# A change to a kernel

A Trainium2 kernel in raw Bass. Each change is traced through the code before it is run; then its result is given, and at the end why.

## The inputs

From the reference program:

~~~python
kernel_name = 'mk_hybrid_d1_jaxref_r8_df8f7e'
~~~

The reference program's inputs, by name, type and shape:

~~~text
L0_attn_a_hidden_state: float32 [4, 512, 128]
L0_attn_a_Wq: float32 [128, 32]
L0_attn_a_bq: float32 [32]
L0_attn_a_Wk: float32 [128, 32]
L0_attn_a_bk: float32 [32]
L0_attn_a_Wv: float32 [128, 32]
L0_attn_a_bv: float32 [32]
L0_attn_a_Wg: float32 [128, 32]
L0_attn_a_bg: float32 [32]
L0_attn_a_Wo: float32 [32, 128]
L0_attn_a_bo: float32 [128]
L0_attn_b_in_proj_w: float32 [128, 512]
L0_attn_b_conv_w: float32 [256, 4]
L0_attn_b_conv_b: float32 [256]
L0_attn_b_x_proj_w: float32 [256, 40]
L0_attn_b_dt_proj_w: float32 [8, 256]
L0_attn_b_dt_proj_b: float32 [256]
L0_attn_b_A_log: float32 [256, 16]
L0_attn_b_D_skip: float32 [256]
L0_attn_b_out_proj_w: float32 [256, 128]
L0_ffn_Wqkv: float32 [6, 128, 3072]
L0_ffn_q_scale: float32 [6, 64]
L0_ffn_k_scale: float32 [6, 64]
L0_ffn_Wo: float32 [6, 1024, 128]
L0_ffn_ln_g: float32 [6, 128]
L0_ffn_ln_b: float32 [6, 128]
L0_ffn_W1: float32 [6, 128, 682]
L0_ffn_b1: float32 [6, 682]
L0_ffn_W2: float32 [6, 341, 128]
L0_ffn_b2: float32 [6, 128]
~~~

## The kernel

This version passes the check below. Parts that the changes do not touch are left out, as marked.

~~~python
import numpy as np
import concourse.bass as bass
from concourse import mybir
from contextlib import ExitStack
F32 = mybir.dt.float32
F32R = mybir.dt.float32r
BF16 = mybir.dt.bfloat16
I32 = mybir.dt.int32
ALU = mybir.AluOpType
ACT = mybir.ActivationFunctionType
AX = mybir.AxisListType
P = 128
B, T, D = 4, 512, 128
EPS = 1e-5
DEPTH, HEADS, DH, WIN = 6, 16, 64, 32
# ... lines 16 to 20 left out
TILES = T // P
# ... lines 22 to 27 left out
PHASE = DEPTH * B
# ... lines 29 to 38 left out
SHIFT = 2 * (CONV - 1)
# ... lines 40 to 46 left out
def wait(eng, sem, value):
    if isinstance(value, int) and value <= 0:
        return
    eng.wait_ge(sem, value)
def build(nc, a):
    ctx = ExitStack()
    with ctx:
        def sb(name, shape, dt=F32):
            return ctx.enter_context(nc.sbuf_tensor(name, shape, dt))
        def sem(name):
            return ctx.enter_context(nc.semaphore(name))
        xm = sb("x_main", [P, B, T])
        xpad = sb("x_ffn", [P, B, SHIFT + T])
        xf = xpad[:, :, SHIFT - 1:]
        ident = sb("ident", [P, P])
        center = sb("center", [P, P])
        mean = sb("mean", [P, P])
        onehot = sb("onehot", [P, 2, P], BF16)
        maskrow = sb("maskrow", [P, CH], BF16)
        eps_t = sb("eps_t", [P, 1])
        rsq_3kk = sb("rsq_3kk", [P, 2 * HEADS])
        CONSTS = ((ident, "ident"), (center, "center"), (mean, "mean"), (onehot, "onehot"), (maskrow, "maskrow"))
        ln_xc = sb("ln_xc", [P, T])
        hidden = sb("hidden", [P, 3, T])
        gelu = sb("gelu", [P, 2, T])
        ln_sq = hidden[:, 1, :]
# ... lines 73 to 78 stand in the diff
        s_ps = [psum[:, 4, :], psum[:, 5, :]]
        o_ps = [psum[:, 6, :], psum[:, 7, :]]
        consts = sem("consts")
        rot_in = sem("rot_in")
        zeroed = sem("zeroed")
        x_in = sem("x_in")
        x_tr = sem("x_tr")
        x_ready = sem("x_ready")
        lnc_mm, lnx_ev, lnv_mm, lnstd_done, ln_rs, ln_diag_done, ln_spread = (
            sem(n) for n in ("lnc_mm", "lnx_ev", "lnv_mm", "lnstd_done", "ln_rs", "ln_diag_done", "ln_spread"))
        out_tr, out_ev, out_st = sem("out_tr"), sem("out_ev"), sem("out_st")
        added = sem("added")
        wqkv_hi = sb("wqkv_hi", [P, 2, 3 * INNER], F32R)
        wqkv_lo = sb("wqkv_lo", [P, 2, 3 * INNER], F32R)
        wqkv_staged = sb("wqkv_staged", [P, 1, WQ])
        live = {}
        live["wo"] = sb("wo", [P, HP, D])
# ... lines 96 to 112 left out
            m["sq"] = fsb("squares", [P, 2, CH])
# ... lines 114 to 148 left out
            gb["sq"] = fsb("gla_state_q", [P, RING, T])
# ... lines 150 to 187 left out
        gs = {n: sem("g_" + n) for n in (
            "in", "zero", "proj_mm", "proj_ev", "spread_sel", "gather_sel", "vb_mm", "kv", "st", "sq", "sum_mm", "o_ev",
            "out_mm")}
        ms = {n: sem("m_" + n) for n in (
# ... lines 192 to 194 left out
        S = {n: sem(n) for n in (
            "xs_hi", "xs_lo", "wstaged", "whi_done", "wconv", "qkv_mm", "sq_done", "m_done", "red_done",
            "seed", "newton", "add_done", "rot_done", "v_ev", "vp0", "vp1", "vp2", "vp3", "pn_done", "oT_ev", "qkT_mm",
            "qkT_ev", "s_mm", "max_done", "sub_done", "den_sum", "exp1_done", "exp0_done", "den_done", "pT_mm", "pT_ev",
# ... lines 199 to 205 stand in the diff
            if c == 0:
                nc.tensor.wait_ge(S["xs_lo"], cnt(it, 1, u, 1))
# ... lines 208 to 216 left out
            nc.tensor.matmul(proj_ps[c % 2], xh, wh, start=True, stop=False)
            nc.tensor.matmul(proj_ps[c % 2], xh, wl, start=False, stop=False)
            nc.tensor.matmul(proj_ps[c % 2], xl, wh, start=False, stop=True).then_inc(S["qkv_mm"], 1)
# ... lines 220 to 302 left out
        def pe_center(e, out=o_ps[0]):
            nc.tensor.wait_ge(S["d1_ev"], cnt(e, 1, TILES))
            nc.tensor.matmul(out, center[:, :], xf[:, e % B, 0:T], start=True, stop=True).then_inc(S["d2_mm"], 1)
        def pe_var(e, out=o_ps[1]):
            nc.tensor.wait_ge(S["xc_ev"], 2 * (e + 1))
            nc.tensor.matmul(out, mean[:, :], ln_sq[:, :], start=True, stop=True).then_inc(S["d3_mm"], 1)
# ... lines 309 to 345 left out
        def pe_norm_center(b, out):
            nc.tensor.wait_ge(x_ready, 2 * B + b + 1)
            wait(nc.tensor, ln_done[2], b)
# ... lines 349 to 355 stand in the diff
                two, three = layer + (j + (u + 2) // TILES) // B, layer + (j + (u + 3) // TILES) // B
                added_ = cnt(it, 1, u)
                proj, nxt, prev = ahead or u + 2 < TILES, ahead or u + 1 < TILES, mlp or u > 0
# ... lines 359 to 365 stand in the diff
                    pe_wo(it, u - 1)
                if nxt:
# ... lines 368 to 371 left out
                    pe_center(it - 1)
                if mlp and u in (1, 2):
# ... lines 374 to 382 stand in the diff
                    pe_norm_center(0, proj_ps[0])
                if proj:
# ... lines 385 to 391 left out
                if norm and u == 2:
                    pe_norm_var(0, proj_ps[1])
# ... lines 394 to 396 left out
                if ahead or u + 3 < TILES:
# ... lines 398 to 428 left out
        def act_square(it, u, c):
            nc.scalar.wait_ge(S["qkv_mm"], cnt(it, NCH, u, c + 1))
            wait(nc.scalar, S["red_done"], cnt(it, QKC, u, c - 1))
            nc.scalar.activation(m["sq"][:, c % 2, :], proj_ps[c % 2], ACT.Square).then_inc(S["sq_done"], 1)
        def act_v(it, u, c):
# ... lines 434 to 437 left out
            nc.scalar.activation(
                m["v"][:, u % 2, :, 256 * c:256 * c + 256].rearrange("p a (i e) -> p i a e", e=DH),
                proj_ps[c % 2].rearrange("p (i a e) -> p i a e", a=2, e=DH), ACT.Copy).then_inc(S["v_ev"], 1)
# ... lines 441 to 456 left out
        def act_probs_t(it, u):
            for g in range(2):
                nc.scalar.wait_ge(S["pT_mm"], cnt(it, 2, u, g + 1))
                wait(nc.scalar, S["o_mm"], cnt(it, 2, u - 1, 2))
                nc.scalar.activation(m["pt"][:, 4 * g:4 * g + 4, :], tr_ps[g].rearrange("p (i q) -> p i q", i=4),
                                     ACT.Copy).then_inc(S["pT_ev"], 1)
        def act_exp_odd(it, u):
# ... lines 464 to 466 left out
            for hp in range(HP):
                last = nc.scalar.activation(m["p"][:, hp, 1, :], s_ps[1][:, 2 * WIN * hp:2 * WIN * (hp + 1)], ACT.Exp,
                                            bias=m["mx"][:, 1, hp:hp + 1],
                                            accum_out=m["den"][:, 1, hp:hp + 1])
            last.then_inc(S["exp1_done"], 1)
        def act_exp_even(it, u):
            nc.scalar.wait_ge(S["sub_done"], cnt(it, 1, u, 1))
            nc.scalar.activation(m["p"][:, :, 0, :], m["p"][:, :, 0, :], ACT.Exp)\
                .then_inc(S["exp0_done"], 1)
        def act_center(e, src=o_ps[0]):
            nc.scalar.wait_ge(S["d2_mm"], e + 1)
            wait(nc.scalar, S["xn1"], e)
            nc.scalar.activation(ln_xc[:, :], src, ACT.Copy).then_inc(S["xc_ev"], 1)
            wait(nc.scalar, S["d5_mm"], e)
# ... lines 481 to 494 stand in the diff
            nc.scalar.activation(ln_rstd[:, :], src, ACT.Ln, bias=eps_t[:, :]).then_inc(S["logv_done"], 1)
            nc.scalar.wait_ge(S["logv_done"], e + 1)
            nc.scalar.activation(ln_rstd[:, :], ln_rstd[:, :], ACT.Exp, scale=-0.5).then_inc(S["rstd_done"], 1)
        def act_gelu(e, j, src=o_ps[1]):
# ... lines 499 to 506 left out
            nc.scalar.activation(m["gl"][:n, j % 2, :], src[:n, :], ACT.Gelu,
                                 bias=m["vec"][:n, 5 + j:6 + j]).then_inc(S["gelu_done"], 1)
        def act_xs(it, u):
# ... lines 510 to 512 left out
            nc.scalar.activation(m["xh"][:, u % 2, :], xf[:, b, t * P:(t + 1) * P], ACT.Copy).then_inc(S["xs_hi"], 1)
        def act_weights(it):
            k = it + B
            nc.scalar.wait_ge(S["wstaged"], (k + 1) * 16)
            nc.scalar.activation(m["wh"][:, (k // 4) % 2, bass.ds((k % 4) * WQ, WQ)], m["wst"][:, 0, :], ACT.Copy)\
                .then_inc(S["whi_done"], 1)
        def act_body(layer, j, mlp, ahead, more, norm=False):
            it = layer * B + j
            for u in range(TILES):
# ... lines 522 to 529 stand in the diff
                    act_square(it, u + 2, 2)
                if nxt:
                    act_qk_t(it, u + 1, (2, 3))
                if proj:
                    act_square(it, u + 2, 3)
                if mlp and u == 0:
                    act_center(it - 1)
# ... lines 537 to 542 stand in the diff
                    act_rstd(it - 1)
                if u == 0 and more:
                    act_weights(it)
                if mlp and u == 2:
                    act_gelu(it - 1, 2)
                if mlp and u in (1, 2):
                    nc.scalar.preload_act_table_set("natural_log_exp_and_others")
                if proj:
                    act_v(it, u + 2, 1)
                if ahead or u + 3 < TILES:
                    act_square(it, u + 3, 0)
                if norm and u == 2:
                    act_norm_square(0, proj_ps[0])
# ... lines 556 to 563 stand in the diff
        def act_ffn(first):
            last = first + PHASE - 1
            act_xs(first, 0)
# ... lines 567 to 575 left out
            nc.scalar.preload_act_table_set("natural_log_exp_and_others")
# ... lines 577 to 594 left out
        V = nc.vector
# ... lines 596 to 619 left out
        def dve_rnorm(it, u):
            n = [0]
            def link(ins):
                n[0] += 1
                ins.then_inc(S["seed"], 1)
                if n[0] < SEED:
                    V.wait_ge(S["seed"], cnt(it, SEED, u, n[0]))
            ss, hs, y, t_ = m["ss"][:, :], m["hs"][:, :], m["ny"][:, :], m["nt"][:, :]
            V.wait_ge(S["red_done"], cnt(it, QKC, u, QKC))
            wait(V, S["newton"], cnt(it, STEPS, u))
# ... lines 630 to 646 left out
        def dve_den(it, u):
            V.wait_ge(S["exp0_done"], cnt(it, 1, u, 1))
            wait(V, S["den_done"], cnt(it, 1, u))
            V.tensor_reduce(m["den"][:, 0, :], m["p"][:, :, 0, :], AX.X, ALU.add).then_inc(S["den_sum"], 1)
# ... lines 651 to 656 left out
        def dve_wo(it, u, src=o_ps[0]):
# ... lines 658 to 661 left out
            V.tensor_tensor(high, src[64:128, 0:P], high, ALU.add).then_inc(S["d1_ev"], 1)
        def dve_norm(e):
# ... lines 664 to 669 left out
            V.tensor_scalar(m["xn"][:, :], m["xn"][:, :], m["vec"][:, 1:2], None, ALU.add).then_inc(S["xn2"], 1)
        def dve_hidden(e, j, src=o_ps[0]):
# ... lines 672 to 674 left out
            V.scalar_tensor_tensor(m["h"][:n, j, :], src[:n, :], m["vec"][:n, 2 + j:3 + j], m["gl"][:n, j % 2, :],
                                   ALU.add, ALU.mult).then_inc(S["hidden_done" if j == 2 else "h_done"], 1)
        def dve_down(e, src=o_ps[0]):
            V.wait_ge(S["d5_mm"], e + 1)
            V.wait_ge(S["d1_ev"], cnt(e, 1, TILES))
            for rows, x in stream(e % B):
                last_ = V.scalar_tensor_tensor(x, src[rows, :], m["vec"][rows, 8:9], x, ALU.add, ALU.add)
            last_.then_inc(S["stream"], 1)
        def dve_sum(b):
            V.wait_ge(S["stream"], PHASE + b + 1)
# ... lines 685 to 694 stand in the diff
                proj, nxt, prev = ahead or u + 2 < TILES, ahead or u + 1 < TILES, mlp or u > 0
# ... lines 696 to 703 stand in the diff
                    dve_wo(it, u - 1)
                if proj:
                    dve_rotate(layer, j, u + 2, (2, 3))
# ... lines 707 to 713 left out
                    dve_rnorm(it, u + 2)
                if mlp and u == 2:
# ... lines 716 to 725 stand in the diff
                    dve_tables(layer + 1, 0)
                if u == 2 and ahead and j == B - 1:
                    dve_tables(layer + 1, 1)
        def dve_weights(it):
# ... lines 730 to 733 left out
            V.tensor_scalar(hi, m["wst"][:, 0, :], 1.0, None, ALU.mult).then_inc(S["whi_done"], 1)
# ... lines 735 to 737 left out
        def dve_ffn(first):
            last, layer = first + PHASE - 1, first // B
# ... lines 740 to 760 left out
        G = nc.gpsimd
        def pool_newton(it, u):
            n = [0]
            def link(ins):
                n[0] += 1
                ins.then_inc(S["newton"], 1)
                G.wait_ge(S["newton"], cnt(it, STEPS, u, n[0]))
            y, t_ = m["ny"][:, :], m["nt"][:, :]
            G.wait_ge(S["seed"], cnt(it, SEED, u, SEED))
            wait(G, S["rot_done"], cnt(it, QKC, u - 1))
# ... lines 771 to 774 left out
        def pool_probs(it, u):
            G.wait_ge(S["den_done"], cnt(it, 1, u, 1))
            for par in range(2):
                p = m["p"][:, :, par, :]
                G.tensor_tensor(p, p, m["rden"][:, u % 2, par, :].unsqueeze(2).to_broadcast([P, HP, 2 * WIN]), ALU.mult).then_inc(S["pn_done"], 1)
        def pool_xs(it, u):
            t, b = u % TILES, (it + u // TILES) % B
            G.wait_ge(S["xs_hi"], cnt(it, 1, u, 1))
            G.tensor_tensor(m["xl"][:, u % 2, :], xf[:, b, t * P:(t + 1) * P], m["xh"][:, u % 2, :].bitcast(F32),
                            ALU.subtract).then_inc(S["xs_lo"], 1)
        def pool_weights(it):
            k = it + B
            at = bass.ds((k % 4) * WQ, WQ)
            G.wait_ge(S["whi_done"], k + 1)
            G.tensor_tensor(m["wl"][:, (k // 4) % 2, at], m["wst"][:, 0, :], m["wh"][:, (k // 4) % 2, at].bitcast(F32),
                            ALU.subtract).then_inc(S["wconv"], 1)
        def pool_rotate(it, u, norm, xs):
            qk = m["qk"][:, u % 2, :]
            wait(G, S["qkT_mm"], cnt(it, 4, u - 1))
            for c in range(QKC):
                G.wait_ge(S["m_done"], cnt(it, QKC, u, c + 1))
# ... lines 796 to 798 left out
                G.tensor_tensor(qk[:, c * CH:(c + 1) * CH].rearrange(half, a=2, e=DH // 2), cos, sin[:, :, ::-1, :], ALU.add)\
                    .then_inc(S["add_done"], 1)
                if norm and c == 0:
# ... lines 802 to 805 left out
            for c in range(QKC):
                G.wait_ge(S["add_done"], cnt(it, QKC, u, c + 1))
# ... lines 808 to 820 stand in the diff
            layer = first // B
            G.wait_ge(zeroed, 3)
# ... lines 823 to 827 left out
            for j in range(B):
                pool_body(layer, j, True, True)
            for l in range(layer + 1, layer + DEPTH - 1):
# ... lines 831 to 837 stand in the diff
            SP.wait_ge(S["v_ev"], cnt(it, 2, u, 2))
            wait(SP, S["o_mm"], (it * TILES + (u - 2)) * 2)
# ... lines 840 to 849 left out
        def sp_weights(k):
            wait(SP, S["wconv"], k)
            SP.dma_start(m["wst"][:, 0, :], a["Wqkv"][(k // 4) % DEPTH, :, bass.ds((k % 4) * WQ, WQ)])\
# ... lines 853 to 861 left out
        def sp_w1(layer):
            wait(SP, S["d4_mm"], 3 * B * layer)
            SP.dma_start(m["w1"][:, :], a["W1"][layer % DEPTH, :, :]).then_inc(S["w1_in"], 16)
# ... lines 865 to 919 left out
        def act_ln(stage):
            n = LN_ORDER[stage] * B
            for b in range(B):
# ... lines 923 to 927 left out
                else:
                    nc.scalar.activation(xf[:, b, 1:1 + T], psum[:, b, :], ACT.Copy).then_inc(lnx_ev, 1)
# ... lines 930 to 936 left out
        def dve_ln(stage):
            n = LN_ORDER[stage] * B
            def scale(b):
                V.wait_ge(ln_spread, n + b + 1)
                if stage % 2:
                    for rows, x in stream(b):
                        last = V.tensor_tensor(x, x, psum[rows, B + b, :], ALU.mult)
                    last.then_inc(ln_done[stage], 1)
                else:
                    V.tensor_tensor(xf[:, b, 1:1 + T], xf[:, b, 1:1 + T], psum[:, B + b, :], ALU.mult)\
                        .then_inc(ln_done[stage], 1)
            for b in range(B):
# ... lines 949 to 953 left out
                V.scalar_tensor_tensor(gelu[:, b % 2, :].rearrange("p (t q) -> p t q", t=TILES),
                                       ident[:, :].unsqueeze(1).to_broadcast([P, TILES, P]), float(P),
                                       ln_cols[:, 1, b, :].unsqueeze(2).to_broadcast([P, TILES, P]),
                                       ALU.mult, ALU.mult).then_inc(ln_diag_done, 1)
            scale(B - 2)
            scale(B - 1)
        def dve_add(stage):
            V.wait_ge(S["stream"], B + PHASE * stage)
# ... lines 962 to 969 left out
        def pe_gla():
            nc.tensor.wait_ge(gs["in"], 16 * len(GLA_IN))
            nc.tensor.wait_ge(ln_done[0], B)
# ... lines 973 to 981 left out
            def gather(v, r):
                nc.tensor.wait_ge(gs["sq"], v + 1)
# ... lines 984 to 1002 left out
            nc.tensor.matmul(s_ps[0], gb["zero"][:, :], gb["v"][:, :], start=False, stop=True).then_inc(gs["sum_mm"], 1)
# ... lines 1004 to 1009 left out
        def act_gla():
            nc.scalar.wait_ge(gs["in"], 16 * len(GLA_IN))
            banks = [proj_ps[0], proj_ps[1], tr_ps[0], tr_ps[1]]
            for j, (dst, func) in enumerate((("q", ACT.Identity), ("k", ACT.Sigmoid), ("g", ACT.Sigmoid),
                                             ("v", ACT.Identity))):
                nc.scalar.wait_ge(gs["proj_mm"], j + 1)
                nc.scalar.activation(gb[dst][:, :], banks[j], func, bias=gb["b"][:, j:j + 1]).then_inc(gs["proj_ev"], 1)
            def select(v, r, first=False):
                if not first:
                    nc.scalar.wait_ge(gs["vb_mm"], v - (RING - 1))
                nc.scalar.activation(gb["spread"][:, r, :, :],
                                     ident[:, :].rearrange("p (b v) -> p b v", v=GK)[:, :, bass.ds(v, 1)]
                                     .to_broadcast([P, B, GK]), ACT.Copy).then_inc(gs["spread_sel"], 1)
# ... lines 1023 to 1033 left out
            nc.scalar.activation(gb["o"][:, :], s_ps[0], ACT.Copy).then_inc(gs["o_ev"], 1)
        def dve_gla():
            V.memset(gb["zero"][:, :], 0.0).then_inc(gs["zero"], 1)
            V.wait_ge(gs["proj_ev"], 4)
            def one(v, r, first=False):
# ... lines 1039 to 1041 left out
                V.tensor_tensor(gla_kv[r], proj_ps[r % 2], gb["k"][:, :], ALU.mult).then_inc(gs["kv"], 1)
                V.wait_ge(gs["kv"], v + 1)
                if not first:
                    V.wait_ge(gs["sq"], v - (RING - 1))
# ... lines 1046 to 1056 left out
        def pool_gla():
            G.wait_ge(gs["proj_ev"], 4)
            def one(v, r, first=False):
                G.wait_ge(gs["st"], v + 1)
                if not first:
                    G.wait_ge(gs["sum_mm"], v - (RING - 1))
                G.tensor_tensor(gb["sq"][:, r, :], gb["st"][:, r, :], gb["q"][:, :], ALU.mult).then_inc(gs["sq"], 1)
# ... lines 1064 to 1071 left out
        front = (psum[:, 6, :], psum[:, 7, :])
# ... lines 1073 to 1076 left out
        def sp_mamba(sp):
            sp.wait_ge(S["qkT_mm"], cnt(PHASE, 4, 0))
            sp.wait_ge(S["rot_done"], cnt(PHASE, QKC, 0))
            sp.dma_start(mb["taps"][:], a["mb_taps"].to_broadcast([P, CONV, DIN])).then_inc(ms["in"], 16)
# ... lines 1081 to 1084 left out
        T_ = nc.tensor
        def mb_conv(b, j, taps):
            if 0 in taps:
                T_.wait_ge(ms["zero"], b + 1)
                T_.wait_ge(ln_done[2], b + 1)
            if 0 in taps and b > 0:
                T_.wait_ge(ms["delta"], 2 * b)
                if j == 1 and b > 1:
                    T_.wait_ge(x_ready, 3 * B + b - 1)
# ... lines 1094 to 1098 left out
        def mb_gate(b, j):
            T_.wait_ge(ms["u_ev"], 2 * b + j + 1)
            T_.matmul(front[j], mb["win"][:, DIN + P * j:DIN + P * j + P], xf[:, b, 1:1 + T], start=True, stop=True)\
                .then_inc(ms["z_mm"], 1)
        def mb_x_proj(b):
            T_.wait_ge(ms["u_ev"], 2 * b + 2)
            T_.wait_ge(ms["z_ev"], 2 * b + 1)
# ... lines 1106 to 1108 left out
        def mb_dt_proj(b, j):
            T_.wait_ge(ms["low"], b + 1)
            if j == 0:
                T_.wait_ge(ms["z_ev"], 2 * b + 2)
            else:
                T_.wait_ge(ms["rest"], b + 1)
            T_.matmul(dt_ps[j], mb["dtw"][:, P * j:P * j + P], mb["xdt"][:, :], start=True, stop=True)\
                .then_inc(ms["dt_mm"], 1)
        def mb_spread(s):
            b, n = divmod(s, NST)
            if n == 0:
                T_.wait_ge(ms["lo"], b + 1)
            if s >= 2:
                T_.wait_ge(ms["h"], 2 * s - 2)
            T_.matmul(mb_b[s % 2], mb["bc"][:, n, :], mb["parts"][:, b % 2, :], start=True, stop=True)\
                .then_inc(ms["b_mm"], 1)
            wait(T_, ms["c_ev"], s)
            T_.matmul(mb_c, mb["bc"][:, NST + n, :], mb["parts"][:, b % 2, :], start=True, stop=True)\
                .then_inc(ms["c_mm"], 1)
        def mb_skip(b):
            wait(T_, ms["yo"], 2 * b)
            for j in range(2):
                last = T_.matmul(mb_y[j], mb["skip"][:, j, :], mb["u"][:, j, :], start=True, stop=False)
            last.then_inc(ms["skip_mm"], 1)
        def mb_state_sum(s, j):
            T_.wait_ge(ms["hc"], 2 * s + j + 1)
            T_.matmul(mb_y[j], ident[:, :], mb["hc"][:, s % 2, j, :], start=False, stop=(s % NST == NST - 1))\
                .then_inc(ms["y_mm"], 1)
        def mb_out(b):
            T_.wait_ge(ms["yo"], 2 * b + 2)
            T_.wait_ge(ms["delta"], 2 * min(b + 2, B))
            for j in range(2):
                last = T_.matmul(out_ps, mb["wout"][:, j, :], mb["yo"][:, j, :], start=(j == 0), stop=(j == 1))
# ... lines 1142 to 1159 stand in the diff
            pe_tail_up(e, 1)
            mb_x_proj(0)
            pe_tail_up(e, 2)
# ... lines 1163 to 1168 stand in the diff
                b, n = divmod(s, NST)
                if n == 1:
                    mb_skip(b)
# ... lines 1172 to 1179 left out
                if b + 1 < B:
                    if n == 0 and b == 0:
                        T_.wait_ge(ms["delta"], 2)
# ... lines 1183 to 1197 stand in the diff
                        mb_gate(b + 1, 1)
                    if n == 6:
                        mb_x_proj(b + 1)
                    if n == 7:
                        mb_dt_proj(b + 1, 0)
                        mb_dt_proj(b + 1, 1)
            mb_state_sum(STEPS_M - 1, 0)
            mb_state_sum(STEPS_M - 1, 1)
            mb_out(B - 1)
        A_ = nc.scalar
        def mb_silu(b):
            A_.wait_ge(ms["conv_mm"], 2 * b + 2)
            wait(A_, ms["skip_mm"], b)
            wait(A_, ms["du"], 2 * b)
            for j in range(2):
                A_.activation(mb["u"][:, j, :], front[j], ACT.Silu, bias=mb["cols"][:, j, 0:1]).then_inc(ms["u_ev"], 1)
            wait(A_, ms["yo"], 2 * (b - 1))
            for j in range(2):
                A_.wait_ge(ms["z_mm"], 2 * b + j + 1)
                A_.activation(mb["zs"][:, b % 2, j, :], front[j], ACT.Silu).then_inc(ms["z_ev"], 1)
        def mb_first_part(b):
            A_.wait_ge(ms["xd_mm"], b + 1)
            wait(A_, ms["dt_mm"], 2 * b)
            A_.activation(mb["xdt"][:, :], front[0][0:RANK, :], ACT.Copy).then_inc(ms["low"], 1)
            wait(A_, ms["c_mm"], NST * (b - 1))
            A_.activation(mb["parts"][:, b % 2, :], front[0], ACT.Copy).then_inc(ms["hi"], 1)
        def mb_middle_part(b):
            A_.wait_ge(ms["rest"], b + 1)
            A_.activation(mb["parts"][64:P, b % 2, :], mb["rest"][64:P, :], ACT.Copy).then_inc(ms["mid"], 1)
        def mb_dt_exp(b, j):
            A_.wait_ge(ms["dt_mm"], 2 * b + j + 1)
            A_.activation(mb["rl"][:, j, :], dt_ps[j], ACT.Relu, bias=mb["b2"][:, j:j + 1]).then_inc(ms["relu"], 1)
            A_.activation(mb["ab"][:, j, :], dt_ps[j], ACT.Abs, bias=mb["b2"][:, j:j + 1]).then_inc(ms["abs"], 1)
            A_.wait_ge(ms["abs"], 2 * b + j + 1)
            wait(A_, ms["poly"], 2 * QUADS * b)
            A_.activation(mb["e"][:, j, :], mb["ab"][:, j, :], ACT.Exp, scale=-1.0).then_inc(ms["exp"], 1)
        def mb_quad(b, i, j):
            A_.wait_ge(ms["exp"], 2 * b + j + 1)
            if i > 0:
                A_.wait_ge(ms["poly"], 2 * QUADS * b + 2 * (i - 1) + j + 1)
            A_.activation(dt_ps[j], mb["e"][:, j, :], ACT.Square, bias=mb["quad"][:, i:i + 1]).then_inc(ms["quad"], 1)
        def mb_relu_back(b, j):
            A_.wait_ge(ms["relu"], 2 * b + j + 1)
            A_.wait_ge(ms["poly"], 2 * QUADS * b + 2 * (QUADS - 1) + j + 1)
            A_.activation(dt_ps[j], mb["rl"][:, j, :], ACT.Copy).then_inc(ms["quad"], 1)
        def mb_decay(s):
            b, n = divmod(s, NST)
            for j in range(2):
                if n == 0:
                    A_.wait_ge(ms["delta"], 2 * b + j + 1)
                if s >= 2:
                    A_.wait_ge(ms["h"], 2 * s + j - 3)
                A_.activation(mb["da"][:, s % 2, j, :], mb["dl"][:, b % 2, j, :], ACT.Exp,
                              scale=mb["a"][:, j, n:n + 1]).then_inc(ms["da"], 1)
            A_.wait_ge(ms["c_mm"], s + 1)
            wait(A_, ms["hc"], 2 * (s - 1))
# ... lines 1254 to 1262 stand in the diff
            mb_silu(0)
            act_gelu(e, 0, tail_ps[0][1])
# ... lines 1265 to 1267 left out
            A_.wait_ge(ms["cols"], 2 + QUADS)
            mb_middle_part(0)
            for j in range(2):
                mb_dt_exp(0, j)
# ... lines 1272 to 1277 stand in the diff
                b, n = divmod(s, NST)
                mb_decay(s)
# ... lines 1280 to 1286 stand in the diff
                    if n == 7:
                        mb_first_part(b + 1)
                    if n == 8:
                        mb_middle_part(b + 1)
                    if n == 9:
# ... lines 1292 to 1302 left out
        def dve_mamba():
            e = PHASE - 1
# ... lines 1305 to 1311 stand in the diff
            V.wait_ge(ms["a1"], 1)
            V.tensor_scalar(mb["a"][:, :, :], mb["a"][:, :, :], -1.0, None, ALU.mult).then_inc(ms["cols"], 1)
            def rest_part(b):
                V.wait_ge(ms["hi"], b + 1)
                V.tensor_tensor(mb["rest"][64:P, :], front[0][64:P, :], mb["parts"][64:P, b % 2, :], ALU.subtract)\
# ... lines 1317 to 1321 left out
            def poly(b, i, j):
# ... lines 1323 to 1325 left out
                V.scalar_tensor_tensor(mb["pl"][:, j, :], dt_ps[j], LOG1P_QUADS[i][1], mb["pl" if i else "e"][:, j, :],
                                       ALU.add, ALU.mult).then_inc(ms["poly"], 1)
            def delta(b, j):
# ... lines 1329 to 1331 left out
                V.scalar_tensor_tensor(mb["dl"][:, b % 2, j, :], mb["pl"][:, j, :], LOG1P_LEAD, dt_ps[j],
                                       ALU.mult, ALU.add).then_inc(ms["delta"], 1)
            def inputs(s):
                b, n = divmod(s, NST)
                V.wait_ge(ms["b_mm"], s + 1)
                for j in range(2):
# ... lines 1338 to 1341 left out
                    V.tensor_tensor(bu_ps[s % 2][j], mb_b[s % 2], mb["du"][:, b % 2, j, :], ALU.mult).then_inc(ms["bu"], 1)
            def scan(s):
                for j in range(2):
# ... lines 1345 to 1347 left out
                    V.tensor_tensor_scan(mb["h"][:, s % 2, j, :], mb["da"][:, s % 2, j, :], bu_ps[s % 2][j], 0.0,
                                         ALU.mult, ALU.add).then_inc(ms["h"], 1)
            def gated(b):
                V.wait_ge(ms["z_ev"], 2 * b + 2)
                wait(V, ms["out_mm"], b)
                for j in range(2):
                    V.wait_ge(ms["y_mm"], 2 * NST * b + 2 * (NST - 1) + j + 1)
                    V.tensor_tensor(mb["yo"][:, j, :], mb_y[j], mb["zs"][:, b % 2, j, :], ALU.mult).then_inc(ms["yo"], 1)
            def residual(b):
                V.wait_ge(ms["out_mm"], b + 1)
                V.tensor_tensor(xm[:, b, :], xm[:, b, :], out_ps, ALU.add).then_inc(x_ready, 1)
# ... lines 1359 to 1361 left out
            dve_hidden(e, 2, tail_ps[2][0])
            last_part(0)
# ... lines 1364 to 1369 stand in the diff
                delta(0, j)
            for s in range(STEPS_M):
                b, n = divmod(s, NST)
                inputs(s)
                if b + 1 < B and n == 7:
                    rest_part(b + 1)
                if b + 1 < B and n == 8:
# ... lines 1377 to 1383 stand in the diff
                    residual(b - 1)
                if b + 1 < B and n in (10, 11, 12, 13):
# ... lines 1386 to 1389 left out
                    delta(b + 1, 1)
            gated(B - 1)
# ... lines 1392 to 1397 stand in the diff
            for j in range(2):
                G.tensor_tensor(mb["skip"][:, j, :], ident[:, :], mb["cols"][:, j, 2:3].to_broadcast([P, P]), ALU.mult)\
                    .then_inc(ms["weights"], 1)
            def du(b, j):
                G.wait_ge(ms["delta"], 2 * b + j + 1)
# ... lines 1403 to 1408 stand in the diff
                b, n = divmod(s, NST)
                G.wait_ge(ms["c_ev"], s + 1)
                for j in range(2):
                    G.wait_ge(ms["h"], 2 * s + j + 1)
# ... lines 1413 to 1418 stand in the diff
        block = ctx.enter_context(nc.Block())
        xin = a["x"].rearrange("b (t p) c -> p (b t) c", p=P)
# ... lines 1421 to 1463 left out
        def _(act):
# ... lines 1465 to 1471 left out
            act.wait_ge(ln_done[3], B)
            act_ffn(PHASE)
            for g in range(B):
                act.wait_ge(out_tr, g + 1)
                nc.scalar.activation(xrows[:, 4 * g:4 * g + 4, :], tr_ps[g % 2].rearrange("p (i c) -> p i c", i=4),
                                     ACT.Copy).then_inc(out_ev, 1)
        def dve_ffn_start(n, stage):
            V.memset(m["kt"][:, :, 0:WIN], 0.0).then_inc(zeroed, 1)
            V.wait_ge(rot_in, 16)
            V.wait_ge(ln_done[stage], B)
            V.wait_ge(zeroed, 3 + n)
        @block.vector
        def _(dve):
            V.memset(xpad[:, :, 0:SHIFT], 0.0).then_inc(zeroed, 1)
            V.memset(eps_t[:, :], EPS).then_inc(zeroed, 1)
# ... lines 1487 to 1510 left out
def constants():
# ... lines 1512 to 1517 left out
    scale = np.power(base[None, :], power[:, None]).astype(np.float32)
# ... lines 1519 to 1556 left out
    for j, (at, n) in enumerate(DT_TILES):
# ... lines 1558 to 1597 left out
~~~

## The check

Each version is built for the chip and then run in the instruction-level simulator with its race detector on. The run must end, and the outputs must be finite and agree with the reference within bounds. A version can fail by a data race, a semaphore race, a deadlock, NaN or inf, wrong values, a read of memory that it has not written, or a refusal by the build. The simulator fills memory that was never written with NaN and refuses most reads of bytes that still belong to an earlier tile.

## Change 1, to the kernel above

~~~diff
--- before.py
+++ after.py
@@ -73,6 +73,7 @@
         ln_rstd = gelu[:, 1, :]
         ln_cols = sb("ln_cols", [P, 2, B, TILES])
         norm_sq = sb("norm_sq", [P, T])
+        norm_cols = sb("norm_cols", [P, 3, TILES])
         psum = ctx.enter_context(nc.psum_tensor("psum", [P, 8, CH], F32))
         proj_ps = [psum[:, 0, :], psum[:, 1, :]]
         tr_ps = [psum[:, 2, :], psum[:, 3, :]]
@@ -199,7 +200,8 @@
             "o_mm", "wo_in", "w1_in", "w2_in", "vec_in", "qks_in", "rots_done", "d1_mm", "d1_ev",
             "d2_mm", "xc_ev", "d3_mm", "logv_done", "rstd_done", "xn1", "xn2", "d4_mm",
             "gelu_done", "h_done", "hidden_done", "d5_mm", "stream")}
-        N = {n: sem("norm_" + n) for n in ("center_mm", "sq", "var_mm", "log", "rs")}
+        N = {n: sem("norm_" + n) for n in (
+            "center_mm", "sq", "var_mm", "var", "log", "seed", "newton", "diag", "spread_mm")}
         ln_done = [sem("ln0_done"), S["stream"], sem("ln2_done"), sem("ln3_done")]
         vp_sem = [S["vp0"], S["vp1"], S["vp2"], S["vp3"]]
         def pe_proj(it, u, c, layer):
@@ -349,7 +351,12 @@
             nc.tensor.matmul(out, center[:, :], xm[:, b, :], start=True, stop=True).then_inc(N["center_mm"], 1)
         def pe_norm_var(b, out):
             nc.tensor.wait_ge(N["sq"], b + 1)
-            nc.tensor.matmul(out, mean[:, :], norm_sq[:, :], start=True, stop=True).then_inc(N["var_mm"], 1)
+            for t in range(TILES):
+                last = nc.tensor.matmul(out[:, t:t + 1], norm_sq[:, t * P:(t + 1) * P], mean[:, 0:1], start=True, stop=True)
+            last.then_inc(N["var_mm"], 1)
+        def pe_norm_spread(b, out):
+            nc.tensor.wait_ge(N["diag"], b + 1)
+            nc.tensor.matmul(out, mean[:, :], norm_sq[:, :], start=True, stop=True).then_inc(N["spread_mm"], 1)
         def pe_body(layer, j, mlp, ahead, norm=False):
             it = layer * B + j
             for u in range(TILES):
@@ -359,7 +366,7 @@
                 if nxt:
                     pe_qk_t(it, u + 1, prev, (0, 1))
                 if norm and u == 3:
-                    pe_norm_center(1, proj_ps[0])
+                    pe_norm_spread(0, proj_ps[1])
                 if proj:
                     pe_proj(it, u + 2, 2, two)
                 if prev:
@@ -374,9 +381,9 @@
                     pe_up(it - 1, u - 1, added_)
                 if mlp and u == 3:
                     pe_down(it - 1, added_)
+                if norm and u == 3:
+                    pe_norm_center(1, proj_ps[0])
                 pe_probs_t(it, u, nxt)
-                if norm and u == 3:
-                    pe_norm_var(1, proj_ps[1])
                 if nxt:
                     pe_scores(it, u + 1, 0)
                 if norm and u == 2:
@@ -481,14 +488,15 @@
             nc.scalar.activation(ln_sq[:, :], src, ACT.Square).then_inc(S["xc_ev"], 1)
         def act_norm_square(b, src):
             nc.scalar.wait_ge(N["center_mm"], b + 1)
-            wait(nc.scalar, N["var_mm"], b)
+            wait(nc.scalar, N["spread_mm"], b)
             nc.scalar.activation(norm_sq[:, :], src, ACT.Square).then_inc(N["sq"], 1)
-        def act_norm_rstd(b, src):
+        def act_norm_seed(b, src):
             nc.scalar.wait_ge(N["var_mm"], b + 1)
-            rs = xf[:, b, 1:1 + T]
-            nc.scalar.activation(rs, src, ACT.Ln, bias=eps_t[:, :]).then_inc(N["log"], 1)
+            wait(nc.scalar, N["diag"], b)
+            nc.scalar.activation(norm_cols[:, 0, :], src[:, 0:TILES], ACT.Identity, bias=eps_t[:, :]).then_inc(N["var"], 1)
+            nc.scalar.activation(norm_cols[:, 1, :], src[:, 0:TILES], ACT.Ln, bias=eps_t[:, :]).then_inc(N["log"], 1)
             nc.scalar.wait_ge(N["log"], b + 1)
-            nc.scalar.activation(rs, rs, ACT.Exp, scale=-0.5).then_inc(N["rs"], 1)
+            nc.scalar.activation(norm_cols[:, 1, :], norm_cols[:, 1, :], ACT.Exp, scale=-0.5).then_inc(N["seed"], 1)
         def act_rstd(e, src=o_ps[1]):
             nc.scalar.wait_ge(S["d3_mm"], e + 1)
             wait(nc.scalar, S["hidden_done"], e)
@@ -522,8 +530,6 @@
                 proj, nxt = ahead or u + 2 < TILES, ahead or u + 1 < TILES
                 if ahead or u + 3 < TILES:
                     act_xs(it, u + 3)
-                if norm and u == 3:
-                    act_norm_square(1, proj_ps[0])
                 if nxt:
                     act_qk_t(it, u + 1, (0, 1))
                 if proj:
@@ -537,6 +543,8 @@
                 if mlp and u in (1, 2):
                     act_gelu(it - 1, u - 1)
                 act_probs_t(it, u)
+                if norm and u == 3:
+                    act_norm_square(1, proj_ps[0])
                 if proj:
                     act_v(it, u + 2, 0)
                 if mlp and u == 0:
@@ -556,8 +564,8 @@
                 if nxt:
                     act_exp_odd(it, u + 1)
                     act_exp_even(it, u + 1)
-                if norm and u >= 2:
-                    act_norm_rstd(u - 2, proj_ps[1])
+                if norm and u == 2:
+                    act_norm_seed(0, proj_ps[1])
                 act_out_t(it, u)
                 if ahead or u + 3 < TILES:
                     act_square(it, u + 3, 1)
@@ -685,10 +693,10 @@
             for rows, x in stream(b):
                 last = V.tensor_tensor(xm[rows, b, :], xm[rows, b, :], x, ALU.add)
             last.then_inc(x_ready, 1)
-        def dve_norm_scale(b, src):
-            V.wait_ge(N["rs"], b + 1)
+        def dve_norm_scale(b, src, rs):
+            V.wait_ge(N["spread_mm"], b + 1)
             V.memset(xpad[0:64, b, SHIFT - 1:SHIFT], 0.0).then_inc(ms["zero"], 1)
-            V.tensor_tensor(xf[:, b, 1:1 + T], src, xf[:, b, 1:1 + T], ALU.mult).then_inc(ln_done[2], 1)
+            V.tensor_tensor(xf[:, b, 1:1 + T], src, rs, ALU.mult).then_inc(ln_done[2], 1)
         def dve_body(layer, j, mlp, ahead, norm=False):
             it = layer * B + j
             for u in range(TILES):
@@ -696,8 +704,10 @@
                 if proj:
                     dve_rotate(layer, j, u + 2, (0,))
                 dve_den(it, u)
-                if norm and u >= 2:
-                    dve_sum(u - 2)
+                if norm and u == 2:
+                    dve_sum(0)
+                if norm and u == 3:
+                    dve_norm_scale(0, *proj_ps)
                 if proj:
                     dve_rotate(layer, j, u + 2, (1,))
                 if prev:
@@ -716,10 +726,8 @@
                     dve_hidden(it - 1, 2)
                 if nxt:
                     dve_softmax_in(it, u + 1)
-                if norm and u == 3:
-                    dve_sum(2)
                 if norm and u >= 2:
-                    dve_norm_scale(u - 2, proj_ps[0])
+                    dve_sum(u - 1)
                 if mlp and u == 0:
                     dve_norm(it - 1)
                 if u == 0 and ahead and j == B - 1:
@@ -808,13 +816,30 @@
                 part = qk[:, c * CH:(c + 1) * CH].rearrange("p (h e) -> p h e", e=DH)
                 G.tensor_tensor(part, part, m["rn"][:, u % 2, HC * c:HC * c + HC].unsqueeze(2)
                                 .to_broadcast([P, HC, DH]), ALU.mult).then_inc(S["rot_done"], 1)
-        def pool_body(layer, j, ahead, more):
+        def pool_norm(b):
+            var, y, t_ = norm_cols[:, 0, :], norm_cols[:, 1, :], norm_cols[:, 2, :]
+            G.wait_ge(N["var"], b + 1)
+            G.wait_ge(N["seed"], b + 1)
+            G.tensor_tensor(t_, y, y, ALU.mult).then_inc(N["newton"], 1)
+            G.wait_ge(N["newton"], 4 * b + 1)
+            G.tensor_tensor(t_, t_, var, ALU.mult).then_inc(N["newton"], 1)
+            G.wait_ge(N["newton"], 4 * b + 2)
+            G.tensor_scalar(t_, t_, -0.5 * P, 1.5 * P, ALU.mult, ALU.add).then_inc(N["newton"], 1)
+            G.wait_ge(N["newton"], 4 * b + 3)
+            G.tensor_tensor(y, y, t_, ALU.mult).then_inc(N["newton"], 1)
+            G.wait_ge(N["newton"], 4 * b + 4)
+            G.tensor_tensor(norm_sq[:, :].rearrange("p (t q) -> p t q", t=TILES),
+                            ident[:, :].unsqueeze(1).to_broadcast([P, TILES, P]),
+                            y.unsqueeze(2).to_broadcast([P, TILES, P]), ALU.mult).then_inc(N["diag"], 1)
+        def pool_body(layer, j, ahead, more, norm=False):
             it = layer * B + j
             for u in range(TILES):
                 if ahead or u + 2 < TILES:
                     pool_rotate(it, u + 2, True, ahead or u + 3 < TILES)
                 else:
                     pool_probs(it, u)
+                if norm and u == 2:
+                    pool_norm(0)
                 if u == 0 and more:
                     pool_weights(it)
         def pool_ffn(first):
@@ -831,7 +856,7 @@
                 for j in range(B):
                     pool_body(l, j, True, True)
             for j in range(B):
-                pool_body(layer + DEPTH - 1, j, j < B - 1, j < B - 1 or first == 0)
+                pool_body(layer + DEPTH - 1, j, j < B - 1, j < B - 1 or first == 0, first == 0 and j == B - 1)
         SP = nc.sync
         def sp_pairs(it, u):
             t = u % TILES
@@ -1142,18 +1167,19 @@
             last.then_inc(ms["out_mm"], 1)
         def pe_mamba():
             e = PHASE - 1
+            pe_norm_var(1, proj_ps[1])
             pe_wo(e, 3, s_ps[0])
-            pe_norm_center(2, proj_ps[0])
+            pe_norm_spread(1, proj_ps[1])
             mamba_in(T_)
             T_.wait_ge(ms["weights"], 3)
             T_.wait_ge(S["oT_ev"], cnt(PHASE, 2, 0))
-            T_.wait_ge(ln_done[2], 1)
             mb_conv(0, 0, (0, 1))
-            pe_norm_var(2, proj_ps[1])
             pe_center(e, s_ps[0])
+            pe_norm_center(2, proj_ps[0])
             mb_conv(0, 0, (2, 3))
             pe_var(e, s_ps[1])
             mb_conv(0, 1, range(CONV))
+            pe_norm_var(2, proj_ps[1])
             pe_tail_up(e, 0)
             mb_gate(0, 0)
             mb_gate(0, 1)
@@ -1163,6 +1189,7 @@
             mb_dt_proj(0, 0)
             mb_dt_proj(0, 1)
             pe_tail_down(e)
+            pe_norm_spread(2, proj_ps[1])
             T_.wait_ge(ln_done[2], 3)
             mb_spread(0)
             for s in range(STEPS_M):
@@ -1183,15 +1210,17 @@
                         pe_norm_center(3, front[0])
                     if n == 1 and b == 0:
                         pe_norm_var(3, front[1])
-                    if n == (2 if b == 0 else 0):
+                    if n == 2 and b == 0:
+                        pe_norm_spread(3, front[1])
+                    if n == (3 if b == 0 else 0):
                         if b == 0:
                             T_.wait_ge(ln_done[2], B)
                         mb_conv(b + 1, 0, (0, 1))
-                    if n == (3 if b == 0 else 2):
+                    if n == (4 if b == 0 else 2):
                         mb_conv(b + 1, 0, (2, 3))
-                    if n == (4 if b == 0 else 3):
+                    if n == (5 if b == 0 else 3):
                         mb_conv(b + 1, 1, (0, 1))
-                    if n == (5 if b == 0 else 4):
+                    if n == (6 if b == 0 else 4):
                         mb_conv(b + 1, 1, (2, 3))
                     if n == 5:
                         mb_gate(b + 1, 0)
@@ -1254,9 +1283,9 @@
             A_.activation(mb["c"][:, s % 2, :], mb_c, ACT.Copy).then_inc(ms["c_ev"], 1)
         def act_mamba():
             e = PHASE - 1
+            act_norm_seed(1, proj_ps[1])
+            act_center(e, s_ps[0])
             act_norm_square(2, proj_ps[0])
-            act_center(e, s_ps[0])
-            act_norm_rstd(2, proj_ps[1])
             act_rstd(e, s_ps[1])
             mamba_in(A_)
             A_.activation(mb["a"][:, :, :], mb["alog"][:, :, :], ACT.Exp).then_inc(ms["a1"], 1)
@@ -1272,6 +1301,8 @@
             for i in range(QUADS):
                 for j in range(2):
                     mb_quad(0, i, j)
+                if i == 0:
+                    act_norm_seed(2, proj_ps[1])
             for j in range(2):
                 mb_relu_back(0, j)
             for s in range(STEPS_M):
@@ -1280,7 +1311,7 @@
                 if s == 1:
                     act_norm_square(3, front[0])
                 if s == 2:
-                    act_norm_rstd(3, front[1])
+                    act_norm_seed(3, front[1])
                 if b + 1 < B:
                     if n == 6:
                         mb_silu(b + 1)
@@ -1305,7 +1336,7 @@
             for i, (mid, _) in enumerate(LOG1P_QUADS):
                 V.memset(mb["quad"][:, i:i + 1], mid).then_inc(ms["cols"], 1)
             dve_wo(e, 3, s_ps[0])
-            dve_norm_scale(2, proj_ps[0])
+            dve_norm_scale(1, *proj_ps)
             dve_norm(e)
             mamba_in(V)
             V.tensor_scalar(mb["b2"][:, :], mb["cols"][:, :, 1], 2.0, None, ALU.mult).then_inc(ms["cols"], 1)
@@ -1364,6 +1395,8 @@
             dve_down(e, tail_ps[1][0])
             dve_sum(3)
             for i in range(QUADS):
+                if i == 2:
+                    dve_norm_scale(2, *proj_ps)
                 for j in range(2):
                     poly(0, i, j)
             for j in range(2):
@@ -1377,7 +1410,7 @@
                     last_part(b + 1)
                 scan(s)
                 if s == 2:
-                    dve_norm_scale(3, front[0])
+                    dve_norm_scale(3, *front)
                 if b > 0 and n == 0:
                     gated(b - 1)
                 if b > 0 and n == 2:
@@ -1392,6 +1425,7 @@
             residual(B - 1)
         def pool_mamba():
             mamba_in(G)
+            e = PHASE - 1
             G.tensor_tensor(mb["wt"][:, :, :], mb["taps"][:, :, :],
                             mb["win"][:, 0:DIN].unsqueeze(1).to_broadcast([P, CONV, DIN]), ALU.mult)\
                 .then_inc(ms["weights"], 1)
@@ -1403,6 +1437,8 @@
                 wait(G, ms["bu"], 2 * NST * (b - 1))
                 G.tensor_tensor(mb["du"][:, b % 2, j, :], mb["dl"][:, b % 2, j, :], mb["u"][:, j, :], ALU.mult)\
                     .then_inc(ms["du"], 1)
+            pool_norm(1)
+            pool_norm(2)
             du(0, 0)
             du(0, 1)
             for s in range(STEPS_M):
@@ -1413,6 +1449,8 @@
                     wait(G, ms["y_mm"], 2 * s + j - 3)
                     G.tensor_tensor(mb["hc"][:, s % 2, j, :], mb["h"][:, s % 2, j, :], mb["c"][:, s % 2, :], ALU.mult)\
                         .then_inc(ms["hc"], 1)
+                if s == 1:
+                    pool_norm(3)
                 if b + 1 < B and n == NST - 2:
                     du(b + 1, 0)
                     du(b + 1, 1)
~~~

### Trace

1. The hunks, in order.
 - `norm_cols` is added: [P,3,4] F32 in SBUF, 48 bytes per partition.
 - The `N` semaphores are renamed and extended: `var`, `seed`, `newton`, `diag` and `spread_mm` come in, `rs` goes.
 - `pe_norm_var` becomes four N=1 matmuls into columns 0..3. `pe_norm_spread` is new and writes a whole bank.
 - `pe_body` places spread(0) and center(1) at u=3. var(1) moves to `pe_mamba`.
 - ACT: `act_norm_seed` replaces `act_norm_rstd`, and square(1) moves later.
 - DVE: `dve_norm_scale` takes two PSUM banks, and `dve_sum` moves.
 - Pool: `pool_norm` is new, called for 0 in the body and for 1, 2, 3 in `pool_mamba`.
 - `pe_mamba`: var, center and spread move, one `ln_done[2]` wait goes, and the b==0 `mb_conv` trips shift by one to n = 3, 4, 5, 6.
 - `act_mamba` and `dve_mamba` move their norm calls to match.

2. Arithmetic of the new norm. With `mean` as the averaging matrix, `out[:, t:t+1]` = norm_sq block transposed times `mean[:, 0:1]`, giving one variance per token in [128,1]. ACT writes var+eps to column block 0 and exp(-0.5 ln) to block 1. Pool computes y·(1.5P − 0.5P·y²·var), which is P·rsqrt. The diagonal times `mean` then spreads rsqrt over all partitions, the factor P cancelling the 1/128. The four `start=True` matmuls clear bits only, and nothing accumulates. The values are right on paper.

3. Could `norm_sq` be overwritten too early? Pool writes the diagonal after `N["seed"] >= b+1`. Seed follows `var_mm >= b+1`, incremented by the fourth matmul, and matmuls complete in program order. The next square waits `wait(nc.scalar, N["spread_mm"], b)`. Both directions are held.

4. Could `norm_cols` race? Block 0 for b+1 is written by ACT after `diag >= b+1` (b+1 norms finished), which covers the Newton reads of b. Pool waits on both `var` and `seed` before reading, and each Newton link is waited: 4b+1, 4b+2, 4b+3, 4b+4. The diagonal reads y after 4b+4. Every read follows a write.

5. Banks 0 and 1 for b=0 and b=1. spread(0) writes bank 1 after diag 1, when both ACT reads of it are done. DVE waits `spread_mm >= 1` and reads banks 0 and 1. center(1) waits `ln_done[2] >= 1`, so bank 0 is free. var(1) waits sq 2, which follows center 2, which follows that same scale, so bank 1 is free too. No unordered access.

6. The operand form of `V.tensor_tensor(xf[:, b, 1:1 + T], src, rs, ALU.mult)`. With `*proj_ps` and `*front`, both inputs are PSUM tensors. The Trainium skill's PSUM page says a VectorE instruction may take at most one tensor input from PSUM, and that a second reads as zeros without an error. That would make the normalised stream zero on the chip. The page names no refusal by the builder, so this is either a refusal (H) or wrong values (F) if the run reaches its end.

7. Is there a cycle at u=3? PE spread(0) needs Pool's diag 1. Pool runs it at u=2 after `pool_probs(it, 2)`, and seed(0) is issued by ACT at the end of u=2. DVE scale(0) then follows den(3), whose exp comes from ACT at u=2. center(1) follows scale(0). The chain moves.

8. The tail for b=1 and b=2. ACT issues seed(1) first, Pool runs norm(1) after `mamba_in(G)`, PE spread(1) follows, then DVE scale(1). `mamba_in` and part of `sp_mamba` are left out. For b=2, var(2) follows `mb_conv(0, 1, ...)`, and seed(2) follows `mb_quad(0, 0, j)`. Pool norm(2), PE spread(2) after `pe_tail_down(e)`, and DVE scale(2) at i == 2 come next. ACT's quad i=2 needs poly i=1, which DVE issues before that scale. The printed waits advance. The banks behind `tail_ps` and `dt_ps` are left out.

9. b=3 in the main loop. center(3) and var(3) use banks 6 and 7 at s=0 and 1. At s=2 PE waits diag 4. ACT seed(3) is at s=2 after decay(2), which needs `hc >= 2`, supplied by Pool's s=0. Pool's norm(3) comes after its s=1 products. DVE scale(3) comes after scan(2). Nothing in that chain needs PE past spread(3), given that mb_spread(2) is issued by then, as the old `ln_done[2]` wait at s=2 already required.

10. The shifted convolutions, run by hand for b=0. At s=3 PE issues `mb_conv(1, 0, (0,1))`, at s=4 `mb_conv(1, 0, (2,3))`, at s=5 `mb_conv(1, 1, (0,1))`, and at s=6 `mb_conv(1, 1, (2,3))`. The gates were not shifted: `if n == 5:` `mb_gate(b + 1, 0)` and `mb_gate(b + 1, 1)` still run at s=5. Does the gate need the last convolution? `mb_gate(1, 0)` begins `T_.wait_ge(ms["u_ev"], 2 * b + j + 1)` with b=1, j=0, so u_ev >= 3.

11. Who raises u_ev to 3? Only `mb_silu` increments it: `mb_silu(0)` gives 1 and 2, and `mb_silu(1)` gives 3. `mb_silu(1)` first waits `A_.wait_ge(ms["conv_mm"], 2 * b + 2)`, that is conv_mm >= 4. The increment in `mb_conv` is left out, but `mb_silu(b)` reads both `front[j]` after 2b+2, so the count is one per finished j: conv(0,0) and conv(0,1) give 2, conv(1,0) gives 3, and conv(1,1) gives 4 with its taps 2 and 3. That instruction sits at s=6 on PE's queue, behind the s=5 gate.

12. Does anything break the circle? PE is blocked at s=5 on u_ev >= 3, ACT at its n == 6 on conv_mm >= 4, and conv_mm 4 lies behind PE's wait. Matmuls are in program order, so none can pass it. In the old code the last convolution was at n=5, printed before the gate in the same trip, and it closed. For b=1 and 2 the last convolution is at n=4, before the gate, so only the first batch hangs.

13. Ranking. The PE/ACT cycle at s=5 is certain on every schedule once the kernel runs, and it prevents any output comparison, so wrong values from the two-PSUM read would not be reached. The competing forecast is a refusal of the two-PSUM `tensor_tensor` at build, which no printed line establishes. The forecast is a deadlock.

Verdict before the run: it deadlocks (chance of passing: 3 in 100).

### Result

The version was refused by the build.

~~~text
AssertionError: tensor_tensor: in0 and in1 cannot both be in PSUM; an instruction reads at most one non-scalar input from PSUM (copy one to SBUF first)
  line 1537, in _: dve_ffn(0)
  line 761, in dve_ffn: dve_body(layer + DEPTH - 1, j, True, j < B - 1, first == 0 and j == B - 1)
  line 710, in dve_body: dve_norm_scale(0, *proj_ps)
  line 699, in dve_norm_scale: V.tensor_tensor(xf[:, b, 1:1 + T], src, rs, ALU.mult).then_inc(ln_done[2], 1)
~~~

## Trying a fix

Step 6 found it: `dve_norm_scale(0, *proj_ps)` passes PSUM banks as `src` and `rs`, the refused in0 and in1; `*front` repeats the slip. One needs an ordered SBUF copy. The gate cycle of steps 10 to 12 needs mending too.

~~~diff
--- before.py
+++ after.py
@@ -202,5 +202,5 @@
             "gelu_done", "h_done", "hidden_done", "d5_mm", "stream")}
         N = {n: sem("norm_" + n) for n in (
-            "center_mm", "sq", "var_mm", "var", "log", "seed", "newton", "diag", "spread_mm")}
+            "center_mm", "sq", "var_mm", "var", "log", "seed", "newton", "diag", "spread_mm", "rs")}
         ln_done = [sem("ln0_done"), S["stream"], sem("ln2_done"), sem("ln3_done")]
         vp_sem = [S["vp0"], S["vp1"], S["vp2"], S["vp3"]]
@@ -697,5 +697,7 @@
             V.wait_ge(N["spread_mm"], b + 1)
             V.memset(xpad[0:64, b, SHIFT - 1:SHIFT], 0.0).then_inc(ms["zero"], 1)
-            V.tensor_tensor(xf[:, b, 1:1 + T], src, rs, ALU.mult).then_inc(ln_done[2], 1)
+            V.tensor_scalar(xf[:, b, 1:1 + T], rs, 1.0, None, ALU.mult).then_inc(N["rs"], 1)
+            V.wait_ge(N["rs"], b + 1)
+            V.tensor_tensor(xf[:, b, 1:1 + T], src, xf[:, b, 1:1 + T], ALU.mult).then_inc(ln_done[2], 1)
         def dve_body(layer, j, mlp, ahead, norm=False):
             it = layer * B + j
@@ -1223,5 +1225,5 @@
                     if n == (6 if b == 0 else 4):
                         mb_conv(b + 1, 1, (2, 3))
-                    if n == 5:
+                    if n == (6 if b == 0 else 5):
                         mb_gate(b + 1, 0)
                         mb_gate(b + 1, 1)
~~~

The multiply now reads one PSUM bank and an SBUF copy; `N["rs"]` orders the copy, and `ln_done[2]` still releases both banks. The destination was already overwritten at this place. For b=0 the gate follows the last convolution and precedes `mb_x_proj`, so ACT can serve both at s=6. One semaphore is added. The main risk is a bank shared through the left-out `tail_ps` or `dt_ps`, or a hidden wait in `mb_conv`. Chance of passing: 75 in 100.

The patched version passed the check.

The run confirms that the build accepts one PSUM input and that the kernel runs to its end with right values; it was not run on a chip. The patch cures the fault. It gives up the single-pass scale for a waited DVE copy, and for b == 0 the gates leave trip 5 for trip 6. The gate hunk was not run alone, so the cycle is not proven by a run. The risk named for `tail_ps`, `dt_ps` and `mb_conv` was a guess at left-out lines; the check found no fault there.

## Why change 1 failed

The rule that decides the case is the one in the message, and the Trainium skill's page on PSUM states the same limit of one tensor input for VectorE. Before the change the second input was `xf[:, b, 1:1 + T]` in SBUF, where ACT had left the reciprocal root, so the limit was kept. The cycle of steps 10 to 12, read from the code but not run, has its own rule: a wait must not stand in its queue ahead of the instruction that the awaited count depends on.

On a chip. The build refuses this version, so no program exists and nothing reaches a chip.

The trace in hindsight. The trace found the cause in step 6 and lost it in step 13. Step 6 left refusal or wrong values open. Step 13 then put the semaphore cycle first as "certain on every schedule once the kernel runs", and set the refusal aside because "no printed line establishes" it. That compared stages in the wrong order: an operand refused by the builder is met before any semaphore wait executes. A rule of the PSUM page broken at four call sites, with build refusal among the outcomes to forecast, made the refusal the stronger choice.

The cycle of steps 10 to 12 was never run, because the build stopped first and the patched version mends both faults at once. Its reading follows from the printed waits, apart from the increment of `conv_mm`, which is left out and was likely one per finished j. So the word "certain" in step 13 claimed more than the printed lines show.

To carry over. When a change turns an SBUF input of a VectorE instruction into a PSUM bank, count its PSUM tensor inputs at every call site, expanding arguments such as `*proj_ps`. Where an operand rule is broken, weigh a refusal by the build before a deadlock, which needs the kernel to run.
